# A change to a kernel

A Trainium2 kernel in raw Bass. Each change is traced through the code before it is run; then its result is given, and at the end why.

## The inputs

From the reference program:

~~~python
kernel_name = 'mk_gnn_preln_d1_gnn_r8_0cdbfd'
_drawn_inputs = setup_inputs
def setup_inputs(seed: int=0):
    np.random.seed(seed)
    _w = jnp.asarray
    def _rec_inputs():
        import jax
        import jax.numpy as jnp
        _gk = jax.random.key(seed)
        x = -0.0008691 + 1 * jax.random.normal(jax.random.fold_in(_gk, 1), (6250, 128), jnp.float32)
        _s = jax.random.randint(jax.random.fold_in(_gk, 2), (100000,), 0, 6250, jnp.int32)
        _d = jax.random.randint(jax.random.fold_in(_gk, 3), (100000,), 0, 6250, jnp.int32)
        _loop = jnp.arange(6250, dtype=jnp.int32)
        src = jnp.concatenate([_s, _d, _loop])
        dst = jnp.concatenate([_d, _s, _loop])
        _o = jnp.argsort(dst, stable=True)
        src = src[_o]
        dst = dst[_o]
        return (x, src, dst)
    x, src, dst = _rec_inputs()
    def _L0_gnn_setup():
        import jax, jax.numpy as jnp
        import numpy as np
        N_NODES = 1250
        N_EDGES = 80000
        IN_CH = 128
        OUT_CH = 128
        key = jax.random.key(seed)
        k1, k2, k3, k4 = jax.random.split(key, 4)
        x = jax.random.normal(k1, (N_NODES, IN_CH), dtype=jnp.float32)
        edge_index = jax.random.randint(k2, (2, N_EDGES), 0, N_NODES, dtype=jnp.int64)
        bound = 1.0 / np.sqrt(2 * IN_CH)
        W = jax.random.uniform(k3, (OUT_CH, 2 * IN_CH), dtype=jnp.float32, minval=-bound, maxval=bound)
        b = jax.random.uniform(k4, (OUT_CH,), dtype=jnp.float32, minval=-bound, maxval=bound)
        return {'x': x, 'W': W, 'b': b, 'edge_index': edge_index}
    _L0_gnn_all = _L0_gnn_setup()
    _L0_gnn_in = {k: v for k, v in _L0_gnn_all.items() if k in ('W', 'b')}
    del _L0_gnn_all
    return {'x': x, 'src': src, 'dst': dst, 'L0_gnn_W': _L0_gnn_in['W'], 'L0_gnn_b': _L0_gnn_in['b']}
def setup_inputs(seed=0):
    import zlib
    import numpy as np
    out = dict(_drawn_inputs(seed))
    spreads = {}
    factors = {}
    for name, (base, spread) in spreads.items():
        noise = np.random.default_rng([zlib.crc32(name.encode()), seed]).standard_normal(out[name].shape)
        drawn = base * np.exp(spread * noise) if base else spread * noise
        out[name] = jnp.asarray(drawn.astype(out[name].dtype))
    for name, factor in factors.items():
        out[name] = (out[name] * factor).astype(out[name].dtype)
    return out
~~~

## The kernel

This version passes the check below. Parts that the changes do not touch are left out, as marked.

~~~python
import math
from contextlib import ExitStack
import concourse.bass as bass
from concourse import mybir
P = 128
F32 = mybir.dt.float32
BF16 = mybir.dt.bfloat16
I32 = mybir.dt.int32
I16 = mybir.dt.int16
U8 = mybir.dt.uint8
F8 = mybir.dt.float8e3
U32 = mybir.dt.uint32
# ... lines 13 to 16 left out
LOW = -(2.0 ** 126)
GROUP = 4
STEPS = 8
GATHERS = 4
SLOTS = 6
FLYING = 2
KS = 64
KM = 48
SPAN = 1792
FAR_NODE = 1 << 16
# ... lines 27 to 35 stand in the diff
FINALS_FROM, FINALS_EVERY = 432, 8
LANDING, MARGIN, MOST_STEPS = 4.6, 1.5, 4
JOINS = 2
UNITS = ((0, 4), (4, 7), (7, 10), (10, 13))
PAD = 8190
MOST_AT_ONCE = 616
IS_SELF = -16384
NO_NODE = -9000.0
SPIKE = 1 << 17
# ... lines 45 to 54 stand in the diff
    per_tile, before, upto = 32.0 / 49, g // 2 * 4, min(g // 2 * 4 + 3, 48)
    low, high = per_tile * before, per_tile * upto
    first = max(0, math.floor(low - 2.75 * math.sqrt(low)))
    count = max(8, -(-(math.ceil(high + 2.75 * math.sqrt(high) + 2) - first) // 4) * 4)
    first = min(first, KM - count)
    return first, first + count
def last_halvings(g):
    first, end = window(g)
    n, left = (end - first) // 4, []
# ... lines 64 to 67 left out
def tree_pieces(g):
    first, end = window(g)
    half = (end - first) // 2 * 100
    costs = [0.17 + half * 0.00052, 0.17 + half * 0.00026]
    if g % 2 or g == 24:
# ... lines 73 to 112 stand in the diff
                    issue = max(issue, landed[(b - FLYING) * GATHERS])
                issue += GATHERS * gather
# ... lines 115 to 118 left out
            now += 0.355
            done.append(now)
# ... lines 121 to 127 stand in the diff
    tiles = -(-nodes // P)
# ... lines 129 to 132 left out
    lastj = nodes - lastp * tiles
    hop = -(-edges // (4 * P))
# ... lines 135 to 141 stand in the diff
    chunks = [(a, min(a + 8, full)) for a in range(0, full, 8)]
# ... lines 143 to 150 stand in the diff
    running_max = nc.dram_tensor("running_max", (CT * P, D), F32, kind="Internal").ap()
    src_pad = nc.dram_tensor("src_pad", (edges + 2 * KS,), I32, kind="Internal").ap()
# ... lines 153 to 159 left out
    most = lastp // 16 * 16
    with ExitStack() as ctx:
        def sb(name, shape, dt):
            return ctx.enter_context(nc.sbuf_tensor(name, shape, dt))
        def sem(name):
            return ctx.enter_context(nc.semaphore(name))
# ... lines 166 to 168 left out
        ohs = sb("ohs", [P, 9816], F32)
        hT = sb("hT", [P, tiles * P], F32)
        rows = sb("rows", [P, SLOTS * GATHERS, D], F32)
        maxima = sb("maxima", [P, 2, STEPS, D], F32)
        sorts_mem = sb("sorts_mem", [P, 2, KS, wide], I16)
        S0, S1 = sorts_mem[:, 0, :, :], sorts_mem[:, 1, :, :]
        k2 = sb("k2", [P, KM, wide], I16)
        M = sb("M", [P, tiles, wide], U8)
        idx = sb("idx", [P, CT], I32)
        fresh = sb("fresh", [P, CT], F32)
        nid = sb("nid", [P, tiles], I16)
        under = sb("under", [P, KM], I16)
# ... lines 181 to 188 stand in the diff
        minus_one = sb("minus_one", [P, 1], F32)
# ... lines 190 to 192 left out
        shift = sb("shift", [P, tiles], F32)
# ... lines 194 to 203 left out
        iota_f = sb("iota_f", [P, P], F32)
# ... lines 205 to 227 left out
        tot = sb("tot", [P, wide], F32)
        cnt = sb("cnt", [P, wide], F32)
# ... lines 230 to 237 stand in the diff
            "p (h j d) -> p h j d", h=2, j=GROUP)
# ... lines 239 to 254 left out
        L = ohs[:, 3008:3008 + wide * KS].bitcast(I32).rearrange("p (j k) -> p j k", k=KS)
        L_pairs = ohs[:, 3008:3008 + wide * KS].bitcast(I32).rearrange("p (i k) -> p i k", k=2 * KS)
# ... lines 257 to 271 stand in the diff
        def bank(i):
            return ps[:, i * 512:(i + 1) * 512]
        def run_at(n):
# ... lines 275 to 281 stand in the diff
        smp_in = sem("smp_in")
# ... lines 283 to 291 left out
        dve_step = sem("dve_step")
# ... lines 293 to 299 left out
        win_in = [sem(f"win_in{i}") for i in range(2)]
# ... lines 301 to 307 stand in the diff
        xn_ready = sem("xn_ready")
# ... lines 309 to 317 left out
        less_hi_made = sem("less_hi_made")
# ... lines 319 to 325 stand in the diff
        own_ready = sem("own_ready")
# ... lines 327 to 369 left out
        def loads_of(h):
            a, z, _ = PARTS[h]
# ... lines 372 to 375 left out
        def _(sp):
# ... lines 377 to 387 left out
            sp.dma_start(base[0:most, :, :], x_rows[0:most, :, :]).then_inc(xs_in, 16)
            sp.dma_start(base[most:lastp, :, :], x_rows[most:lastp, :, :]).then_inc(xs_in, 16)
            sp.dma_start(base[lastp:P, 0:lastj, :], x[lastp * tiles:nodes, :][None, :, :]).then_inc(xs_in, 16)
            for g, (a, z) in enumerate(spans):
                sp.wait_ge(near_ready, g + 1)
                sp.dma_start(near_tiles[:, a:z, :], x_nat[:, a:z, :]).then_inc(near_out, 16)
            sp.wait_ge(chk_pad_set, 1)
            sp.dma_start(chk_i[0:chk_p, 0:chk_w], dst.rearrange("(p t) -> p t", t=chk_w)).then_inc(chk_in, 16)
# ... lines 396 to 399 left out
            def winners_store(b):
                a, z = batches[b]
                sp.wait_ge(m_ready, b + 1)
                if b >= 4 and stored[0] < b - 3:
                    sp.wait_ge(m_out[b % 4], 16 * (b // 4))
# ... lines 405 to 408 left out
            def load(t):
                b = t // 2
# ... lines 411 to 417 stand in the diff
                sp.dma_start(oh_bytes[t % OHS], winners[t:t + 1, :].to_broadcast([P, tiles * P])).then_inc(bytes_in[t % OHS], 16)
            def maxima_store(i):
                sp.wait_ge(chain, (i + 1) * STEPS - (i == all_blocks - 1))
# ... lines 421 to 427 stand in the diff
                        left_of_tree = len(tree_pieces(trees_begun - 1))
                    left_of_tree -= 1
# ... lines 430 to 447 left out
            def result_store(g):
                a, z = spans[g]
                sp.wait_ge(final_ready, g + 1)
# ... lines 451 to 466 left out
        def _(act):
# ... lines 468 to 481 left out
            def normalise(g):
# ... lines 483 to 485 left out
                for j in range(*spans[g]):
                    last = nc.scalar.activation(xn[:, g % 2, j - spans[g][0], :], x_nat[:, j, :], ACT.Identity,
# ... lines 488 to 521 left out
            for g, (a, z) in enumerate(spans):
                act.wait_ge(self_made, g + 1)
                nc.scalar.copy(base[:, a:z, :], bank(g % 3)[:, 0:(z - a) * D].rearrange("p (j d) -> p j d", d=D)).then_inc(base_ready, 1)
            for g, (a, z) in enumerate(spans):
                act.wait_ge(own_made, g + 1)
                nc.scalar.copy(acc[:, a * P:z * P], bank(3 + g % 3)[:, 0:(z - a) * P]).then_inc(own_ready, 1)
            def distances(g):
# ... lines 529 to 533 left out
                first, end = window(g)
# ... lines 535 to 537 left out
            def one_hot(t):
# ... lines 539 to 553 stand in the diff
                distances(g)
# ... lines 555 to 619 left out
        def _(pool):
# ... lines 621 to 644 left out
            for h, (a, z, _) in enumerate(PARTS):
                pool.wait_ge(starts_ready, h + 1)
                for j in range(a + a % 2, z, 2):
                    nc.gpsimd.indirect_dma_start(L_pairs[:, j // 2, :], None, src_pad[:, None],
                                                 bass.IndirectOffsetOnAxis(start_i[:, j:j + 1], 0)).then_inc(list_in[h], 16)
            def finals(a, z):
                cap = next(cap for cut, cap in CUTS if z <= cut)
# ... lines 652 to 655 left out
            def stored(blocks):
                for i in (blocks - 1, blocks - 2):
# ... lines 658 to 667 stand in the diff
                    pool.wait_ge(gathered[(b - FLYING) % SLOTS], 16 * gathers_of(b - FLYING))
                for n in range(b * GATHERS, (b + 1) * GATHERS):
                    if is_step(n):
                        nc.gpsimd.indirect_dma_start(
                            rows[:, n % (SLOTS * GATHERS), :], None, near_table[:, :],
                            bass.IndirectOffsetOnAxis(idx[:, n:n + 1], 0)).then_inc(gathered[b % SLOTS], 16)
# ... lines 674 to 692 left out
        def _(pe):
            pe.wait_ge(ident_set, 1)
            pe.wait_ge(below_ready, 4)
            for c in range(4):
                last = nc.tensor.matmul(count_ps, below[:, c, :], ones[:, 0:1], start=c == 0, stop=c == 3)
# ... lines 698 to 701 left out
            def transposes(g):
# ... lines 703 to 706 left out
                for i in range(z - a):
                    last = nc.tensor.transpose(bank(g % 2)[:, i * D:(i + 1) * D], xn[:, g % 2, i, :], ident[:, :])
                last.then_inc(xT_made, 1)
            def near_products(g):
# ... lines 711 to 714 left out
                for j in range(a, z):
                    last = nc.tensor.matmul(bank(2 + g % 2)[:, (j - a) * D:(j - a + 1) * D], hT[:, j * P:(j + 1) * P],
# ... lines 717 to 724 left out
            def whole(g):
# ... lines 726 to 728 left out
                for j in range(a, z):
                    last = nc.tensor.matmul(bank(4 + g % 3)[:, (j - a) * D:(j - a + 1) * D], hT[:, j * P:(j + 1) * P],
# ... lines 731 to 797 left out
        def _(dve):
            own = [0]
            def then(ins):
                own[0] += 1
                ins.then_inc(dve_step, 1)
            def settled():
                dve.wait_ge(dve_step, own[0])
# ... lines 805 to 850 left out
            def statistics(h):
# ... lines 852 to 863 left out
                V.scalar_tensor_tensor(var[:, at], var[:, at], 1.0 / D, std[:, at], ALU.mult, ALU.add).then_inc(var_ready, 1)
            def scales(h):
# ... lines 866 to 869 left out
                V.scalar_tensor_tensor(shift[:, at], twice_mean[:, at], -0.5, rstd[:, at],
                                       ALU.mult, ALU.mult).then_inc(rstd_ready, 1)
            def find(a, z):
                for k in range(a // 8, z // 8):
# ... lines 874 to 880 stand in the diff
                then(V.scalar_tensor_tensor(start[:, at], start[:, at], begin_f[:, 0:1], past[:, at], ALU.add, ALU.max))
                settled()
                then(V.tensor_scalar(start[:, at], start[:, at], float(edges), 0.0, ALU.min, ALU.max))
                settled()
                a, z, _ = PARTS[h]
                V.tensor_copy(start_i[:, a:z], start[:, a:z]).then_inc(starts_ready, 1)
                then(V.tensor_tensor(deg[:, a:z], start[:, a + 1:z + 1], start[:, a:z], ALU.subtract))
# ... lines 888 to 891 left out
            then(V.scalar_tensor_tensor(nid[:, :], has[:, 0:tiles], NO_NODE, tgt_i[:, 0:tiles], ALU.mult, ALU.add))
            dve.wait_ge(look_set, 1)
# ... lines 894 to 907 stand in the diff
            then(V.tensor_tensor(flags[:, 0:1], win[:, WIN - 1:WIN], tgt[:, tiles:wide], ALU.is_lt))
            then(V.scalar_tensor_tensor(flags[:, 11:12], win[:, 0:1], tgt[:, 0:1], is_last[:, :], ALU.is_ge, ALU.mult))
# ... lines 910 to 923 left out
            def check():
                dve.wait_ge(chk_in, 32)
                for u, v in in_parts(0, chk_w + 1):
                    then(V.tensor_copy(chk[0:chk_p, u:v], chk_i[0:chk_p, u:v]))
                yield
                settled()
                gap = chk_i[0:chk_p, 0:chk_w].bitcast(F32)
                then(V.scalar_tensor_tensor(gap, chk[0:chk_p, 1:chk_w + 1], 0.0, chk[0:chk_p, 0:chk_w],
                                            ALU.add, ALU.is_lt, accum_out=flags[0:chk_p, 2:3]))
                yield
                settled()
                then(V.scalar_tensor_tensor(gap, chk[0:chk_p, 1:chk_w + 1], 0.0, chk[0:chk_p, 0:chk_w],
                                            ALU.add, ALU.not_equal, accum_out=flags[0:chk_p, 3:4]))
                yield
            def columns(h):
                a, z, _ = PARTS[h]
                return a, z, (wide if z == tiles else z)
            def lists(h):
                a, z, q = columns(h)
                dve.wait_ge(list_in[h], 16 * loads_of(h))
                for j, place in ((a + a % 2, iota_f), (a + 1 - a % 2, from_end)):
                    n = len(range(j, q, 2))
                    for u, v in in_parts(0, KS, MOST_AT_ONCE // n):
                        then(V.tensor_tensor(S1[:, u:v, j:q:2], place[:, u:v, None].to_broadcast([P, v - u, n]),
                                             deg[:, None, j:q:2].to_broadcast([P, v - u, n]), ALU.is_ge))
                settled()
                for u, v in in_parts(0, KS, MOST_AT_ONCE // (z - a)):
                    then(V.scalar_tensor_tensor(S0[:, u:v, a:z], S1[:, u:v, a:z], float(PAD),
                                                L[:, a + 1:z + 1, :].rearrange("p j k -> p k j")[:, u:v, :], ALU.mult, ALU.max))
                settled()
                for u, v in in_parts(0, KS, 2 * MOST_AT_ONCE // (z - a)):
                    then(V.tensor_tensor(S1[:, u:v, a:z], S0[:, u:v, a:z], nid[:, None, a:z].to_broadcast([P, v - u, z - a]),
                                         ALU.is_equal))
                settled()
                for u, v in in_parts(0, KS, MOST_AT_ONCE // (z - a)):
                    then(V.scalar_tensor_tensor(S0[:, u:v, a:z], S1[:, u:v, a:z], float(IS_SELF), S0[:, u:v, a:z],
                                                ALU.mult, ALU.add))
                settled()
# ... lines 962 to 971 left out
            def sort_step(h, i):
                a, z, q = columns(h)
                settled()
                one, two = ((S0, S1), (S1, S0))[i % 2]
                one, two = one[:, :, a:q], two[:, :, a:q]
                m, d = steps_of_sort[i]
                if d == 0 and m > 2:
                    one = one.rearrange("p (b m) j -> p b m j", m=m)
                    two = two.rearrange("p (b m) j -> p b m j", m=m)
                    lo, hi = slice(0, m // 2), slice(m - 1, m // 2 - 1, -1)
                    then(V.tensor_tensor(two[:, :, lo, :], one[:, :, lo, :], one[:, :, hi, :], ALU.min))
                    then(V.tensor_tensor(two[:, :, hi, :], one[:, :, lo, :], one[:, :, hi, :], ALU.max))
                else:
                    d = max(d, 1)
                    one = one.rearrange("p (b m) j -> p b m j", m=2 * d)
                    two = two.rearrange("p (b m) j -> p b m j", m=2 * d)
                    then(V.tensor_tensor(two[:, :, 0:d, :], one[:, :, 0:d, :], one[:, :, d:2 * d, :], ALU.min))
                    then(V.tensor_tensor(two[:, :, d:2 * d, :], one[:, :, 0:d, :], one[:, :, d:2 * d, :], ALU.max))
            def tile_numbers():
# ... lines 991 to 994 left out
                for u, v in ((0, KM // 2), (KM // 2, KM)):
                    V.tensor_tensor(k2[:, u:v, :], S1[:, u:v, :], tiles_of[:, u:v, :], ALU.add).then_inc(k2_ready, 1)
                dve.wait_ge(k2_ready, 2)
            def loser_flags(h):
# ... lines 999 to 1002 left out
                eq = e1[h][:, 0:KS * n].rearrange("p (k j) -> p k j", k=KS)
# ... lines 1004 to 1010 stand in the diff
                yield
                then(V.memset(ne[:, 0:1, :], 1))
                then(V.memset(eq[:, 0:1, :], 0))
                settled()
# ... lines 1015 to 1021 stand in the diff
                    then(V.tensor_tensor(eq[:, c:e, :], J[:, c - 1:e - 1, :], under[:, c:e, None].to_broadcast([P, e - c, n]),
# ... lines 1023 to 1034 left out
                for u, v in in_parts(0, KS, MOST_AT_ONCE // n):
                    then(V.scalar_tensor_tensor(eq[:, u:v, :], J[:, u:v, :], float(P - 1), eq[:, u:v, :], ALU.is_equal, ALU.max))
# ... lines 1037 to 1093 stand in the diff
                    so_far = shift[:, u - 1:u] if u else 0.0
                    then(V.tensor_tensor_scan(shift[:, u:v], stays[:, u:v], minus_one[:, 0:1].to_broadcast([P, v - u]), so_far,
                                              ALU.add, ALU.max))
                    yield
# ... lines 1098 to 1106 stand in the diff
                then(V.tensor_scalar(flags[:, 5:6], tot[:, n:n + 1], float(CT - first - 1), None, ALU.is_gt))
# ... lines 1108 to 1119 left out
                settled()
# ... lines 1121 to 1138 stand in the diff
                        for u, v in in_parts(s, e, 2 * MOST_AT_ONCE):
                            then(V.tensor_scalar(moves[:, u:v], word[:, u + d:v + d], 1 << (SHIFT_AT + i), None, ALU.bitwise_and))
                    yield
                    for s, e in spots:
                        for u, v in in_parts(s, e):
                            settled()
                            then(V.copy_predicated(word[:, u:v], moves[:, u:v], word[:, u + d:v + d]))
                            if not step:
                                yield
                    if step:
# ... lines 1149 to 1155 stand in the diff
                then(V.tensor_scalar(of_j, done[:, 0:cap], J_AT, 63, ALU.logical_shift_right, ALU.bitwise_and))
                settled()
                then(V.tensor_tensor(fresh[:, at + 1:at + cap], of_j[:, 1:cap], of_j[:, 0:cap - 1], ALU.not_equal))
                if h:
# ... lines 1160 to 1172 stand in the diff
                b, i = n // GATHERS, n // STEPS
# ... lines 1174 to 1179 left out
                if is_step(n):
                    V.scalar_tensor_tensor(run_at(n + 1), run_at(n), fresh[:, n:n + 1],
                                           rows[:, n % (SLOTS * GATHERS), :], ALU.add, ALU.max).then_inc(chain, 1)
            def tree(g):
# ... lines 1184 to 1196 left out
                if g % 2 or g == len(batches) - 1:
                    a = batches[g - g % 2][0]
                    n, places = z - a, quarter
                    dve.wait_ge(y_free, g + 1)
                    for left in last_halvings(g):
# ... lines 1202 to 1204 left out
                        places = left
# ... lines 1206 to 1210 left out
            def verdict():
                settled()
                V.memset(spare[:, 1:2], 0.0).then_inc(flags_ready, 1)
            def disorder_sum():
# ... lines 1215 to 1221 left out
                V.tensor_copy(disorder[:, :], spare[:, 0:1]).then_inc(disorder_ready, 1)
# ... lines 1223 to 1234 left out
            for i in range(len(steps_of_sort)):
# ... lines 1236 to 1268 stand in the diff
                    disorder_sum()
                if name == "tree":
                    if left_of_tree == 0:
                        minima = tree(trees_begun)
                        left_of_tree = len(tree_pieces(trees_begun))
# ... lines 1274 to 1281 left out
            def join(g):
# ... lines 1283 to 1288 left out
                V.tensor_tensor(rowsF[:, a:z, :], rowsF[:, a:z, :], base[:, a:z, :], ALU.add).then_inc(final_ready, 1)
# ... lines 1290 to 1308 left out
~~~

## The check

Each version is built for the chip and then run in the instruction-level simulator with its race detector on. The run must end, and the outputs must be finite and agree with the reference within bounds. A version can fail by a data race, a semaphore race, a deadlock, NaN or inf, wrong values, a read of memory that it has not written, or a refusal by the build. The simulator fills memory that was never written with NaN and refuses most reads of bytes that still belong to an earlier tile.

## Change 1, to the kernel above

~~~diff
--- before.py
+++ after.py
@@ -27,9 +27,9 @@
 LOOK_FROM, LOOK_FROM_STEP = -76, 236
 LOOK_TO, LOOK_TO_STEP = 735, 292
 NEAR_SPAN = LOOK_TO + LOOK_TO_STEP
-PARTS = ((0, 15, 136), (15, 49, 368))
-FIRST_CAP = 192
-LEFT = FIRST_CAP - PARTS[0][2]
+PARTS = ((0, 7, 64), (7, 21, 128), (21, 49, 312))
+LEFT = (0, 40, 64, 0)
+LAST = len(PARTS) - 1
 OHS, AHEAD = 8, 6
 CHUNK = 481
 CUTS = ((36, 400), (44, 472), (47, 496), (49, 504))
@@ -45,10 +45,22 @@
 J_AT = 13
 SHIFT_AT = 19
 J_BIAS = 2
+def steps_before(h):
+    return sum(c for _, _, c in PARTS[:h])
+def places(h):
+    a, z, _ = PARTS[h]
+    return (z - a) * KS + LEFT[h]
+def kept(h):
+    return PARTS[h][2] + LEFT[h + 1]
 def stages(h):
-    a, z, _ = PARTS[h]
-    return ((z - a) * KS + LEFT * h - 1).bit_length()
-FLAG_PIECES, WORD_PIECES = 6, 5
+    return (places(h) - 1).bit_length()
+def in_parts(at, end, most=MOST_AT_ONCE):
+    parts = -(-(end - at) // most)
+    marks = [at + (end - at) * i // parts // 2 * 2 for i in range(parts)] + [end]
+    return list(zip(marks, marks[1:]))
+def stride_of_spots(h, i):
+    d = 1 << i
+    return 2 * d if 2 * d >= 2 * kept(h) or i == stages(h) - 1 else 0
 EARLY_TREES = 6
 TREES_FROM = 2
 def window(g):
@@ -73,40 +85,56 @@
         costs += [0.17 + n * 200 * 0.00052 for n in last_halvings(g)] + [0.4]
     return [("tree", c) for c in costs]
 def schedule():
-    pieces = [("lists", 11.0, 2.2), ("check", 1.1, 1.5), ("check", 1.9, 1.5), ("check", 1.9, 1.5)]
-    pieces += [("sort", 1.42, 1.5)] * 21 + [("tiles", 2.3, 1.7)]
-    pieces += [("flags", cost, 1.8) for cost in (2.05, 2.6, 2.5, 2.5, 1.4)]
-    pieces += [("words", cost, 1.8) for cost in (3.5, 1.2, 1.2, 1.2, 3.0, 1.2, 3.0)]
-    trees = 0
-    for i in range(stages(1)):
-        long = i < stages(1) - 3
-        pieces += [("move", 1.5, 1.5)] + [("move", 0.8, 1.5)] * 4 if long else [("move", 0.8, 1.5), ("move", 1.3, 1.5)]
-        if TREES_FROM <= i < TREES_FROM + EARLY_TREES:
-            pieces += [(name, cost, 1.6) for name, cost in tree_pieces(trees)]
-            trees += 1
-    pieces += [("list", 2.2, 1.4), ("verdict", 0.2, 1.3)]
-    pieces += [("disorder", 0.8, 1.3)]
+    pieces, trees = [], 0
+    for h in range(1, LAST + 1):
+        columns = PARTS[h][1] - PARTS[h][0]
+        share = columns / 34
+        pieces += [("lists", h, 0.6 + 10.8 * share, 2.0)]
+        if h == 1:
+            pieces += [("check", h, 1.1, 1.6), ("check", h, 1.9, 1.6), ("check", h, 1.9, 1.6)]
+        pieces += [("sort", h, 0.3 + 1.14 * share, 1.5)] * 21
+        if h == LAST:
+            pieces += [("tiles", h, 2.3, 1.7)]
+        pieces += [("flags", h, 0.4 + cost * share, 1.7) for cost in (2.0, 2.5, 2.4, 2.4, 1.2)]
+        if h == LAST:
+            pieces += [("words", h, cost, 1.7) for _ in in_parts(0, places(h)) for cost in (1.3,)]
+            pieces += [("words", h, cost, 1.7) for cost in (2.6, 1.2, 2.6)]
+        else:
+            pieces += [("words", h, cost, 1.7) for cost in (2.1, 1.5, 2.0, 1.8)]
+        for i in range(stages(h)):
+            end = places(h) - (1 << i)
+            if stride_of_spots(h, i):
+                pieces += [("move", h, 0.6, 1.5), ("move", h, 1.0, 1.5)]
+            else:
+                pieces += [("move", h, 0.1 + 0.00062 * end, 1.5)]
+                pieces += [("move", h, 0.1 + 0.00128 * (v - u), 1.5) for u, v in in_parts(0, end)]
+            if h == LAST and TREES_FROM <= i < TREES_FROM + EARLY_TREES:
+                pieces += [(name, h, cost, 1.6) for name, cost in tree_pieces(trees)]
+                trees += 1
+        pieces += [("list", h, 2.2, 1.4)]
+    pieces += [("verdict", LAST, 0.2, 1.3), ("disorder", LAST, 0.8, 1.3)]
     for t in range(49):
         for r in range(4):
-            pieces += [("round", (2.15, 1.65, 1.65, 1.65)[r], 1.26)]
+            pieces += [("round", LAST, (2.15, 1.65, 1.65, 1.65)[r], 1.26)]
         if trees < 25:
-            pieces += [(name, cost, 1.3) for name, cost in tree_pieces(trees)]
+            pieces += [(name, LAST, cost, 1.3) for name, cost in tree_pieces(trees)]
             trees += 1
-    first, total = PARTS[0][2], PARTS[0][2] + PARTS[1][2]
+    total = steps_before(LAST + 1)
+    first_of = {steps_before(h): h for h in range(1, LAST + 1)}
     finals = {FINALS_FROM + g * FINALS_EVERY: GROUP for g in range(CUTS[0][0] // GROUP)}
-    now, issue, n, landed, done, listed, steps = 0.0, 0.0, 0, [], [], None, []
-    for name, cost, gather in pieces:
+    now, issue, n, landed, done, listed, steps = 0.0, 0.0, 0, [], [], {}, []
+    for name, h, cost, gather in pieces:
         now += cost
         if name == "list":
-            listed = now
+            listed[h] = now
         here = []
         while n < total and len(here) < MOST_STEPS:
             if len(landed) <= n:
                 b = n // GATHERS
-                if n == first:
-                    if listed is None:
+                if n in first_of:
+                    if first_of[n] not in listed:
                         break
-                    issue = max(issue, listed)
+                    issue = max(issue, listed[first_of[n]])
                 if b >= SLOTS:
                     issue = max(issue, done[(b - SLOTS + 1) * GATHERS - 1] + 0.2)
                 if b >= FLYING:
@@ -121,7 +149,7 @@
             here.append(n)
             n += 1
         steps.append(here)
-    return [name for name, _, _ in pieces], steps, list(range(n, total)), first, total
+    return [(name, h) for name, h, _, _ in pieces], steps, list(range(n, total)), total
 def edgeconv(nc, x, src, dst, W, b, out):
     nodes, D = x.shape
     edges = src.shape[0]
@@ -135,7 +163,7 @@
     WIN = SPAN + hop + 1
     chk_p = 125
     chk_w = edges // chk_p
-    CT = sum(c for _, _, c in PARTS)
+    CT = steps_before(LAST + 1)
     early_groups = CUTS[0][0] // GROUP
     spans = [(a, min(a + GROUP, tiles)) for a in range(0, tiles, GROUP)]
     groups = len(spans)
@@ -143,8 +171,8 @@
     halves = [(0, 24), (24, tiles)]
     batches = [(a, min(a + 2, tiles)) for a in range(0, tiles, 2)]
     rounds = len(UNITS)
-    names, served, rest_steps, first_steps, all_steps = schedule()
-    first_blocks, all_blocks = first_steps // STEPS, all_steps // STEPS
+    names, served, rest_steps, all_steps = schedule()
+    all_blocks = all_steps // STEPS
     assert D == P and tiles == 49 and rest and 0 < lastj and CUTS[-1] == (tiles, CT) and lastp == P - 1
     assert chk_p * chk_w == edges and (4 * P - 1) * hop < edges and UNITS[-1][1] * CHUNK >= nodes
     near_table = nc.dram_tensor("near_table", (tiles * P, D), F32, kind="Internal").ap()
@@ -181,8 +209,8 @@
         over = sb("over", [P, KM], I16)
         last_j = sb("last_j", [P, 1], F32)
         left_count = sb("left_count", [P, 1], F32)
-        left_sb = sb("left", [P, LEFT], I32)
-        left_real_sb = sb("left_real", [P, LEFT], F32)
+        left_sb = [sb(f"left{h}", [P, max(LEFT[h], 1)], I32) for h in range(LAST + 1)]
+        left_real_sb = [sb(f"left_real{h}", [P, max(LEFT[h], 1)], F32) for h in range(LAST + 1)]
         twice_mean = sb("twice_mean", [P, tiles], F32)
         var = sb("var", [P, tiles], F32)
         j_bias = sb("j_bias", [P, tiles], F32)
@@ -230,8 +258,8 @@
         has = sb("has", [P, wide], F32)
         end_f = sb("end_f", [P, tiles], F32)
         end_row = sb("end_row", [P, tiles], I32)
-        flags = sb("flags", [P, 14], F32)
-        flag_s = sb("flag_s", [P, 14], F32)
+        flags = sb("flags", [P, 16], F32)
+        flag_s = sb("flag_s", [P, 16], F32)
         disorder = sb("disorder", [P, 1], I32)
         spare = sb("spare", [P, 4], F32)
         xn = k2[:, :, :].rearrange("p k j -> p (k j)").bitcast(F32)[:, 0:2 * GROUP * D].rearrange(
@@ -257,15 +285,16 @@
         chk_i = ohs[:, 6208:6208 + chk_w + 1].bitcast(I32)
         chk = ohs[:, 7868:7868 + chk_w + 1]
         stats = ohs[:, 9520:9520 + tiles * 6].rearrange("p (j c) -> p j c", c=6)
-        prefix = [ohs[:, 0:960]]
-        picks = [ohs[:, 1920:2880], ohs[:, 2416:4832]]
-        e1 = [ohs[:, 960:1440].bitcast(I16), ohs[:, 4832:6048].bitcast(I16)]
-        e2 = [ohs[:, 1440:1920].bitcast(I16), ohs[:, 6048:7264].bitcast(I16)]
-        z_of_second = PARTS[1][1] - PARTS[1][0]
-        loser_bits = e1[1][:, 0:KS * (z_of_second + 1)].rearrange("p (k j) -> p k j", k=KS)[:, :, 0:z_of_second]
+        prefix = [ohs[:, 448:896], ohs[:, 936:1872]]
+        picks = [ohs[:, 0:448], ohs[:, 0:936], ohs[:, 2416:4832]]
+        e1 = [ohs[:, 896:1120].bitcast(I16), ohs[:, 7144:7592].bitcast(I16), ohs[:, 4832:6048].bitcast(I16)]
+        e2 = [ohs[:, 1120:1344].bitcast(I16), ohs[:, 7592:8040].bitcast(I16), ohs[:, 6048:7264].bitcast(I16)]
+        last_columns = PARTS[LAST][1] - PARTS[LAST][0]
+        loser_bits = e1[LAST][:, 0:KS * (last_columns + 1)].rearrange("p (k j) -> p k j", k=KS)[:, :, 0:last_columns]
         rows_f = rows[:, :, :].rearrange("p t d -> p (t d)")
         second_shift = ohs[:, 0:2416]
         words = [[rows_f[:, i * 1024:(i + 1) * 1024].bitcast(I32) for i in range(3)],
+                 [ohs[:, 1872:2808].bitcast(I32), ohs[:, 2808:3744].bitcast(I32), ohs[:, 6208:7144].bitcast(I32)],
                  [ohs[:, 4832:7248].bitcast(I32), ohs[:, 7264:9680].bitcast(I32), ohs[:, 2416:4832].bitcast(I32)]]
         rowsF = hT[:, :].rearrange("p (j d) -> p j d", d=D)
         ps = ctx.enter_context(nc.psum_tensor("ps", [P, 8 * 512], F32))
@@ -275,7 +304,7 @@
             return maxima[:, n // STEPS % 2, n % STEPS, :]
         wT_ps = bank(7)[:, 0:2 * D]
         count_ps = bank(7)[:, 256:257]
-        flag_ps = bank(7)[:, 0:14]
+        flag_ps = bank(7)[:, 0:16]
         x_pad_set = sem("x_pad_set")
         base_pad_set = sem("base_pad_set")
         chk_pad_set = sem("chk_pad_set")
@@ -301,7 +330,7 @@
         far_ready = sem("far_ready")
         look_set = sem("look_set")
         starts_ready = sem("starts_ready")
-        list_in = [sem(f"list_in{h}") for h in range(2)]
+        list_in = [sem(f"list_in{h}") for h in range(LAST + 1)]
         var_ready = sem("var_ready")
         std_ready = sem("std_ready")
         rstd_ready = sem("rstd_ready")
@@ -319,7 +348,7 @@
         mid_ready = sem("mid_ready")
         less_mid_made = sem("less_mid_made")
         low_ready = sem("low_ready")
-        lists_ready = [sem(f"lists_ready{h}") for h in range(2)]
+        lists_ready = [sem(f"lists_ready{h}") for h in range(LAST + 1)]
         flags_ready = sem("flags_ready")
         flags_made = sem("flags_made")
         own_made = sem("own_made")
@@ -411,7 +440,7 @@
                 if t >= OHS:
                     sp.wait_ge(oh_used, t - OHS + 1)
                 elif t == 3:
-                    sp.wait_ge(lists_ready[1], 1)
+                    sp.wait_ge(lists_ready[LAST], 1)
                 for c in range(stored[0], b + 1):
                     sp.wait_ge(m_out[c % 4], 16 * (c // 4 + 1))
                 stored[0] = max(stored[0], b + 1)
@@ -421,7 +450,7 @@
                 sp.dma_start(running_by_part[:, i * STEPS:(i + 1) * STEPS, :],
                              maxima[:, i % 2, :, :]).then_inc(maxima_out[i % 2], 16)
             trees_begun, left_of_tree, rounds_done = 0, 0, 0
-            for k, name in enumerate(names):
+            for k, (name, _) in enumerate(names):
                 if name == "tree":
                     if left_of_tree == 0:
                         trees_begun += 1
@@ -539,15 +568,15 @@
                 act.wait_ge(bytes_in[t % OHS], 16 * (t // OHS + 1))
                 nc.scalar.activation(oh[t % OHS], oh_bytes[t % OHS], ACT.Abs_reciprocal_sqrt, bias=spike[:, 0:1],
                                      scale=float(SPIKE), saturate=False).then_inc(oh_ready, 1)
-            a, z, _ = PARTS[1]
-            numbers, at = words[1][1], LEFT + (z - a) * KS
+            a, z, _ = PARTS[LAST]
+            numbers, left, at = words[LAST][1], LEFT[LAST], places(LAST)
             act.wait_ge(k2_ready, 2)
             for j in range(a, z):
-                last = nc.scalar.activation(numbers[:, LEFT + (j - a) * KS:LEFT + (j - a + 1) * KS], S1[:, :, j], ACT.Identity,
+                last = nc.scalar.activation(numbers[:, left + (j - a) * KS:left + (j - a + 1) * KS], S1[:, :, j], ACT.Identity,
                                             bias=j_bias[:, j:j + 1])
             last.then_inc(numbers_ready, 1)
             act.wait_ge(losers_known, 2)
-            nc.scalar.activation(picks[1][:, LEFT:at].rearrange("p (j k) -> p j k", k=KS),
+            nc.scalar.activation(picks[LAST][:, left:at].rearrange("p (j k) -> p j k", k=KS),
                                  loser_bits.rearrange("p k j -> p j k"), ACT.Identity, bias=one_step[:, 0:1],
                                  scale=-float(1 << SHIFT_AT)).then_inc(stays_ready, 1)
             for g in range(EARLY_TREES):
@@ -658,10 +687,9 @@
                     pool.wait_ge(maxima_out[i % 2], 16 * stores_until(i))
             pool.wait_ge(near_out, 16 * groups)
             for b in range(all_steps // GATHERS):
-                if b == 0:
-                    pool.wait_ge(lists_ready[0], 1)
-                if b == first_steps // GATHERS:
-                    pool.wait_ge(lists_ready[1], 1)
+                for h in range(LAST + 1):
+                    if b * GATHERS == steps_before(h):
+                        pool.wait_ge(lists_ready[h], 1)
                 if b >= SLOTS:
                     pool.wait_ge(chain, (b - SLOTS + 1) * GATHERS)
                 if b >= FLYING:
@@ -874,7 +902,7 @@
                     look = win[:, max(0, LOOK_FROM + k * LOOK_FROM_STEP):min(LOOK_TO + k * LOOK_TO_STEP, WIN)]
                     then(V.max_index(pos[:, 8 * k:8 * k + 8], tgt[:, 8 * k:8 * k + 8], look))
             def begins(h):
-                at = (slice(0, 16), slice(16, 56))[h]
+                at = (slice(0, 8), slice(8, 24), slice(24, 56))[h]
                 settled()
                 then(V.tensor_tensor(start[:, at], pos[:, at], look_i[:, :, :].rearrange("p g n -> p (g n)")[:, at], ALU.add))
                 settled()
@@ -894,14 +922,16 @@
             dve.wait_ge(win_in[0], 16)
             then(V.tensor_copy(win[:, 0:NEAR_SPAN], win_i[:, 0:NEAR_SPAN]))
             settled()
-            find(0, 16)
+            find(0, 8)
             begins(0)
             statistics(1)
             dve.wait_ge(win_in[1], 16)
             then(V.tensor_scalar(win[:, NEAR_SPAN:WIN], win_i[:, NEAR_SPAN:WIN], fill[:, 0:1], None, ALU.max))
             settled()
-            find(16, 56)
+            find(8, 24)
             begins(1)
+            find(24, 56)
+            begins(2)
             scales(1)
             dve.wait_ge(rstd_ready, 2)
             then(V.tensor_scalar(twice_mean[:, :], nid[:, :], 0.0, None, ALU.is_ge))
@@ -1004,7 +1034,7 @@
                 ne = e2[h][:, 0:KS * n].rearrange("p (k j) -> p k j", k=KS)
                 settled()
                 then(V.scalar_tensor_tensor(std[:, a:z], S1[:, 0, a:z], 0.0, twice_mean[:, a:z], ALU.is_ge, ALU.mult,
-                                            accum_out=flags[:, 9 + h:10 + h]))
+                                            accum_out=flags[:, (9, 10, 14)[h]:(9, 10, 14)[h] + 1]))
                 then(V.tensor_scalar(J, S, 7, None, ALU.logical_shift_right))
                 for u, v in in_parts(1, KS, 2 * MOST_AT_ONCE // n):
                     then(V.tensor_tensor(ne[:, u:v, :], S[:, u:v, :], S[:, u - 1:v - 1, :], ALU.not_equal))
@@ -1015,7 +1045,7 @@
                 if h == 0:
                     dve.wait_ge(limits_set, 1)
                 u, o = closes[0], opens[-1]
-                at = PARTS[0][2] * h
+                at = steps_before(h)
                 far = fresh[:, at:at + o * n // 2].bitcast(I16).rearrange("p (k j) -> p k j", k=o)
                 then(V.tensor_tensor(eq[:, 1:u, :], J[:, 1:u, :], J[:, 0:u - 1, :], ALU.is_equal))
                 for c, e in in_parts(u, KM, 2 * MOST_AT_ONCE // n):
@@ -1037,57 +1067,71 @@
                 yield
                 settled()
                 real = z - a
-                if h:
+                if h == LAST:
                     for u, v in in_parts(0, KS, 2 * MOST_AT_ONCE // real):
                         V.tensor_tensor(loser_bits[:, u:v, :], loser_bits[:, u:v, :], ne[:, u:v, 0:real], ALU.mult).then_inc(losers_known, 1)
                     yield
                     return
-                lin = picks[h][:, LEFT * h:LEFT * h + real * KS].rearrange("p (j k) -> p k j", k=KS)
+                lin = picks[h][:, LEFT[h]:places(h)].rearrange("p (j k) -> p k j", k=KS)
                 for u, v in in_parts(0, KS, MOST_AT_ONCE // real):
                     then(V.tensor_tensor(lin[:, u:v, :], eq[:, u:v, 0:real], ne[:, u:v, 0:real], ALU.mult))
                 yield
-                settled()
-                yield
-            def first_words():
-                a, z, _ = PARTS[0]
-                n, at = z - a, (z - a) * KS
-                pick, r = picks[0][:, 0:at], prefix[0][:, 0:at]
-                settled()
-                then(V.tensor_tensor_scan(r, pick, minus_one[:, 0:1].to_broadcast([P, at]), 0.0, ALU.add, ALU.add))
-                by_j = words[0][0][:, 0:at].rearrange("p (j k) -> p j k", k=KS)
+            def counted_words(h):
+                a, z, steps = PARTS[h]
+                n, left, at = z - a, LEFT[h], places(h)
+                pick, r = picks[h][:, 0:at], prefix[h][:, 0:at]
+                word, shift = words[h][0], words[h][1]
+                if left:
+                    then(V.tensor_copy(pick[:, 0:left], left_real_sb[h][:, :]))
+                    then(V.tensor_copy(word[:, 0:left], left_sb[h][:, :]))
+                settled()
+                for u, v in in_parts(0, at):
+                    so_far = r[:, u - 1:u] if u else 0.0
+                    then(V.tensor_tensor_scan(r[:, u:v], pick[:, u:v], minus_one[:, 0:1].to_broadcast([P, v - u]), so_far,
+                                              ALU.add, ALU.add))
+                    settled()
+                yield
+                by_j = word[:, left:at].rearrange("p (j k) -> p j k", k=KS)
                 sorted_by_j = S1[:, :, a:z].rearrange("p k j -> p j k")
                 number_by_j = iota_f[:, a + J_BIAS:z + J_BIAS, None].to_broadcast([P, n, KS])
                 for u, v in in_parts(0, n, MOST_AT_ONCE // KS):
                     then(V.scalar_tensor_tensor(by_j[:, u:v, :], number_by_j[:, u:v, :], float(1 << J_AT), sorted_by_j[:, u:v, :],
                                                 ALU.mult, ALU.add))
+                then(V.tensor_scalar(cnt[:, 0:n + 1], iota_f[:, 0:n + 1], float(KS), float(left), ALU.mult, ALU.add))
+                if left:
+                    then(V.tensor_scalar(tot[:, 0:1], r[:, left - 1:left], float(left), None, ALU.add))
+                else:
+                    then(V.memset(tot[:, 0:1], 0.0))
+                yield
                 settled()
                 for u, v in in_parts(0, at):
-                    then(V.scalar_tensor_tensor(words[0][1][:, u:v], r[:, u:v], -float(1 << SHIFT_AT), pick[:, u:v],
+                    then(V.scalar_tensor_tensor(shift[:, u:v], r[:, u:v], -float(1 << SHIFT_AT), pick[:, u:v],
                                                 ALU.mult, ALU.mult))
-                then(V.scalar_tensor_tensor(tot[:, 1:n + 1], iota_f[:, 1:n + 1], float(KS), r[:, KS - 1:at:KS], ALU.mult, ALU.add))
-                then(V.memset(tot[:, 0:1], 0.0))
+                then(V.tensor_tensor(tot[:, 1:n + 1], cnt[:, 1:n + 1], r[:, left + KS - 1:at:KS], ALU.add))
+                yield
                 settled()
                 then(V.tensor_tensor(has[:, 0:n], tot[:, 1:n + 1], tot[:, 0:n], ALU.is_gt))
-                then(V.tensor_scalar(flags[:, 4:5], tot[:, n:n + 1], float(FIRST_CAP - 1), None, ALU.is_gt))
-                then(V.tensor_scalar(end_f[:, a:z], tot[:, 1:n + 1], float(FIRST_CAP - 1), None, ALU.min))
-                then(V.tensor_scalar(left_count[:, :], tot[:, n:n + 1], float(PARTS[0][2]), None, ALU.subtract))
-                settled()
+                then(V.tensor_scalar(flags[:, (4, 15)[h]:(4, 15)[h] + 1], tot[:, n:n + 1], float(kept(h) - 1), None, ALU.is_gt))
+                then(V.tensor_scalar(end_f[:, a:z], tot[:, 1:n + 1], float(kept(h) - 1), float(steps_before(h)), ALU.min, ALU.add))
+                then(V.tensor_scalar(left_count[:, :], tot[:, n:n + 1], float(steps), None, ALU.subtract))
                 for u, v in in_parts(0, at):
-                    then(V.tensor_tensor(words[0][0][:, u:v], words[0][0][:, u:v], words[0][1][:, u:v], ALU.bitwise_or))
+                    then(V.tensor_tensor(word[:, u:v], word[:, u:v], shift[:, u:v], ALU.bitwise_or))
+                settled()
                 then(V.tensor_tensor(cnt[:, 0:n], end_f[:, a:z], has[:, 0:n], ALU.mult))
                 settled()
                 then(V.scalar_tensor_tensor(end_row[:, a:z], cnt[:, 0:n], float(P), part_f[:, 0:1].to_broadcast([P, n]),
                                             ALU.mult, ALU.add))
-            def second_words():
-                a, z, _ = PARTS[1]
-                n, at = z - a, (z - a) * KS + LEFT
-                stays, shift = picks[1][:, 0:at], second_shift[:, 0:at]
-                word, numbers = words[1][0], words[1][1]
-                first = PARTS[0][2]
+                yield
+            def last_words():
+                a, z, _ = PARTS[LAST]
+                n, left, at = z - a, LEFT[LAST], places(LAST)
+                stays, shift = picks[LAST][:, 0:at], second_shift[:, 0:at]
+                word, numbers = words[LAST][0], words[LAST][1]
+                first = steps_before(LAST)
                 step = float(1 << SHIFT_AT)
-                then(V.tensor_scalar(stays[:, 0:LEFT], left_real_sb[:, :], -step, step, ALU.mult, ALU.add))
-                then(V.tensor_copy(numbers[:, 0:LEFT], left_sb[:, :]))
-                then(V.tensor_scalar(cnt[:, 0:n], iota_f[:, 1:n + 1], float(KS), float(LEFT), ALU.mult, ALU.add))
+                then(V.tensor_scalar(stays[:, 0:left], left_real_sb[LAST][:, :], -step, step, ALU.mult, ALU.add))
+                then(V.tensor_copy(numbers[:, 0:left], left_sb[LAST][:, :]))
+                then(V.tensor_scalar(cnt[:, 0:n], iota_f[:, 1:n + 1], float(KS), float(left), ALU.mult, ALU.add))
                 dve.wait_ge(stays_ready, 1)
                 settled()
                 for u, v in in_parts(0, at):
@@ -1098,9 +1142,9 @@
                     settled()
                 for u, v in in_parts(0, at):
                     then(V.scalar_tensor_tensor(word[:, u:v], stays[:, u:v], 0.0, shift[:, u:v], ALU.is_equal, ALU.mult))
-                then(V.scalar_tensor_tensor(tot[:, 1:n + 1], shift[:, LEFT + KS - 1:at:KS], -1.0 / step, cnt[:, 0:n],
+                then(V.scalar_tensor_tensor(tot[:, 1:n + 1], shift[:, left + KS - 1:at:KS], -1.0 / step, cnt[:, 0:n],
                                             ALU.mult, ALU.add))
-                then(V.tensor_scalar(tot[:, 0:1], shift[:, LEFT - 1:LEFT], -1.0 / step, float(LEFT), ALU.mult, ALU.add))
+                then(V.tensor_scalar(tot[:, 0:1], shift[:, left - 1:left], -1.0 / step, float(left), ALU.mult, ALU.add))
                 yield
                 settled()
                 then(V.tensor_tensor(has[:, 0:n], tot[:, 1:n + 1], tot[:, 0:n], ALU.is_gt))
@@ -1121,18 +1165,12 @@
                 then(V.scalar_tensor_tensor(end_row[:, a:z], cnt[:, 0:n], float(P), part_f[:, 0:1].to_broadcast([P, n]),
                                             ALU.mult, ALU.add))
                 yield
-            def in_parts(at, end, most=MOST_AT_ONCE):
-                parts = -(-(end - at) // most)
-                marks = [at + (end - at) * i // parts // 2 * 2 for i in range(parts)] + [end]
-                return list(zip(marks, marks[1:]))
             def compact(h):
-                a, z, _ = columns(h)
-                T = (z - a) * KS + LEFT * h
-                cap = PARTS[1][2] if h else FIRST_CAP
+                T, cap = places(h), kept(h)
                 word, moves = words[h][0], words[h][2]
                 for i in range(stages(h)):
                     d = 1 << i
-                    step = 2 * d if 2 * d >= 2 * cap or i == stages(h) - 1 else 0
+                    step = stride_of_spots(h, i)
                     spots = [(s, min(s + cap, T - d)) for s in range(0, T - d, step)] if step else [(0, T - d)]
                     settled()
                     for s, e in spots:
@@ -1149,7 +1187,7 @@
                         yield
             def loser_list(h):
                 cap = PARTS[h][2]
-                at = sum(c for _, _, c in PARTS[:h])
+                at = steps_before(h)
                 done, low, of_j = words[h][0], words[h][1][:, 0:cap], words[h][2][:, 0:cap]
                 settled()
                 then(V.tensor_scalar(low, done[:, 0:cap], (1 << J_AT) - 1, None, ALU.bitwise_and))
@@ -1160,13 +1198,14 @@
                     then(V.tensor_scalar(fresh[:, at:at + 1], of_j[:, 0:1], last_j[:, 0:1], None, ALU.not_equal))
                 else:
                     then(V.memset(fresh[:, at:at + 1], 1.0))
+                if h < LAST:
+                    then(V.tensor_scalar(left_sb[h + 1][:, :], done[:, cap:kept(h)], (1 << SHIFT_AT) - 1, None, ALU.bitwise_and))
+                    then(V.tensor_scalar(left_real_sb[h + 1][:, :], iota_f[:, 0:LEFT[h + 1]], left_count[:, 0:1], None, ALU.is_lt))
+                V.tensor_scalar(idx[:, at:at + cap], low, float(nodes - 1), None, ALU.min).then_inc(lists_ready[h], 1)
+                settled()
+                then(V.tensor_scalar(fresh[:, at:at + cap], fresh[:, at:at + cap], LOW, None, ALU.mult))
+                if h < LAST:
                     then(V.tensor_copy(last_j[:, :], of_j[:, cap - 1:cap]))
-                    then(V.tensor_scalar(left_sb[:, :], done[:, cap:FIRST_CAP], (1 << SHIFT_AT) - 1, None, ALU.bitwise_and))
-                V.tensor_scalar(idx[:, at:at + cap], low, float(nodes - 1), None, ALU.min).then_inc(lists_ready[h], 1)
-                settled()
-                then(V.tensor_scalar(fresh[:, at:at + cap], fresh[:, at:at + cap], LOW, None, ALU.mult))
-                if not h:
-                    then(V.tensor_scalar(left_real_sb[:, :], iota_f[:, 0:LEFT], left_count[:, 0:1], None, ALU.is_lt))
                 dve.wait_ge(lists_ready[h], 1)
                 settled()
             def chain_step(n):
@@ -1236,33 +1275,37 @@
                 sort_step(0, i)
             for _ in loser_flags(0):
                 pass
-            first_words()
+            for _ in counted_words(0):
+                pass
             for _ in compact(0):
                 pass
             loser_list(0)
-            checks, flagging, wording, moving = check(), loser_flags(1), second_words(), compact(1)
-            wordings, sorts, trees_begun, left_of_tree, dense_rounds = 0, 0, 0, 0, 0
-            for k, name in enumerate(names):
+            checks = check()
+            flagging, moving = ([make(h) for h in range(LAST + 1)] for make in (loser_flags, compact))
+            wording = [counted_words(h) for h in range(LAST)] + [last_words()]
+            sorts = [0] * (LAST + 1)
+            last_begun, trees_begun, left_of_tree, dense_rounds = False, 0, 0, 0
+            for k, (name, h) in enumerate(names):
                 if name == "lists":
-                    lists(1)
+                    lists(h)
                 if name == "check":
                     next(checks)
                 if name == "sort":
-                    sort_step(1, sorts)
-                    sorts += 1
+                    sort_step(h, sorts[h])
+                    sorts[h] += 1
                 if name == "tiles":
                     tile_numbers()
                 if name == "flags":
-                    next(flagging)
+                    next(flagging[h])
                 if name == "words":
-                    if wordings == 0:
+                    if h == LAST and not last_begun:
                         dve.wait_ge(near_out, 16 * groups)
-                    next(wording)
-                    wordings += 1
+                        last_begun = True
+                    next(wording[h])
                 if name == "move":
-                    next(moving)
+                    next(moving[h])
                 if name == "list":
-                    loser_list(1)
+                    loser_list(h)
                 if name == "verdict":
                     verdict()
                 if name == "disorder":
~~~

### Trace

1. Hunks in order.
- PARTS becomes three parts, (0,7,64), (7,21,128), (21,49,312). LEFT becomes (0,40,64,0) and LAST is 2.
- New helpers are `steps_before`, `places`, `kept`, `in_parts` and `stride_of_spots`; `stages` is rewritten.
- `schedule` emits (name, h) pairs. CT follows from `steps_before`, and the block count from `schedule`.
- `left_sb` and `left_real_sb` become lists. `flags`, `flag_s` and `flag_ps` widen from 14 to 16.
- `prefix`, `picks`, `e1`, `e2` and `words` are laid out anew in `ohs`; `words[0]` stays in `rows`.
- `list_in` and `lists_ready` get three semaphores each.
- SP waits on `lists_ready[LAST]`. ACT uses LAST offsets. Pool waits on each part's `lists_ready`.
- DVE: `begins`/`find` in three parts, the flag columns, `counted_words`, `last_words`, `compact`, `loser_list`, and the main loop.

2. Counts. `steps_before` gives 0, 64, 192, 504, and CT = 504 matches the last CUTS entry. `places` is 448, 936, 1856; `kept` is 104, 192, 312; `stages` is 9, 10, 11. Parts begin at blocks 0, 16 and 48, all whole multiples of GATHERS, so `if b * GATHERS == steps_before(h)` fires for every part.

3. Does the list loading cover the columns? For h=0, pairs j=0..6 fill L columns 0..7, and `L[:, a + 1:z + 1, :]` reads 1..7. For h=1, pairs 8..20 fill 8..21 and 8..21 are read. For h=2, pairs 22..48 fill 22..49 and 22..49 are read. `begins` computes starts 0..7, 8..23 and 24..55, while `deg` needs indices up to 7, 21 and 49. Covered.

4. Do the new `ohs` regions destroy something live? L starts at 3008, and part 2's first pair sits at 3008 + 22*64 = 4416. `words[1]` takes 1872:2808, 2808:3744 and 6208:7144. The first two touch L only below column 12, which lists(0) and lists(1) have consumed before the words pieces. The third lies on `chk_i` (6208:7859). The three check pieces, which wait `chk_in` at 32, precede the h=1 moves on DVE. `e1[1]` and `e2[1]` are 448 wide, and 64*14 int16 is 448 words. `picks[LAST]` needs 1856 of 2416. These fit.

5. Do the generators yield as often as the pieces ask? `counted_words` yields 4 times against 4 pieces. `last_words` is 4 scan parts plus 3, as scheduled: 1856/616 rounds up to 4. In `compact`, a long stage has 1 + parts pieces, using the same `in_parts` over T-d. `loser_flags` loses one yield on the non-last path; its remaining final yield matches the one that the LAST path takes. The counts agree on the printed lines.

6. `loser_list`, h=0, operand placement. `done, low, of_j = words[h][0], words[h][1][:, 0:cap], words[h][2][:, 0:cap]`, with `words[0] = [rows_f[:, i * 1024:(i + 1) * 1024]...]`. So `of_j` is `rows_f` columns 2048:2112. `rows` is [P, 24, 128], and 2048/128 = 16: `of_j` is the first half of gather slot 16.

7. `loser_list`, h=0, order before and after. Before, `last_j` was copied from `of_j` ahead of the instruction that posts `lists_ready[0]`. Now the order is:
 - `V.tensor_scalar(idx[:, at:at + cap], low, ...).then_inc(lists_ready[h], 1)`
 - `settled()`, then the in-place scaling of `fresh`
 - `then(V.tensor_copy(last_j[:, :], of_j[:, cap - 1:cap]))`
 The copy reads `rows_f` column 2111, slot 16 column 63, after the semaphore has been posted. For h=1 the later place avoids overwriting `last_j` while the `fresh[:, at:at + 1]` comparison may still read it. For h=0 it leaves a read of `rows` behind the release.

8. What does Pool wait for before writing slot 16? `near_out` comes first, from SP stores that do not depend on this copy. Trip b=0 waits `lists_ready[0]` at 1, which the idx instruction meets. Trip b=1 adds no wait. Trip b=2 waits `gathered[0]`, and b=3 waits `gathered[1]`. Trip b=4, with n=16..19, waits `gathered[2]`, and since 4 < SLOTS there is no `chain` wait. Gather n=16 writes `rows[:, 16, :]`, all 128 columns, on every partition.

9. Is there any other edge from the copy to that gather? The copy increments `dve_step` only, and `settled()` waits for it on DVE alone. The closing `dve.wait_ge(lists_ready[h], 1)` also holds only DVE. `chain` first appears for Pool at b=6. The waits on `gathered` come from DMA completions of gathers 0..11, which depend on `idx` and not on the copy. Engines run independently and are ordered only by semaphores, as the Trainium skill's architecture overview states. Nothing orders the DVE read against the DMA write.

10. Would the time gap serve as protection? Two rounds of gathers must land before b=4, while the copy follows two short DVE instructions, so the copied value would very probably still be right. That is timing, not order, and a detector working from semaphores sees the unordered pair.

11. Are other reads of `words[0]` late? `left_sb[1]` reads `done[:, 64:104]` (slot 0), but before the idx instruction. `left_real_sb` uses `iota_f` and `left_count`, both outside `rows`. `low` is read by the idx instruction itself. Only the `last_j` copy is late. For h=1, `words[1]` is in `ohs`, where these gathers do not write.

12. Flag columns: h=2 writes column 14 and h=1 writes column 15, within 16; `flag_ps` ends far below `count_ps` at 256. The lines that clear and consume `flags` are left out, so no finding rests there.

13. Weighing. Layout, counts and waits elsewhere hold on the printed lines. The definite fault is the moved `last_j` copy: it reads slot 16 of `rows` after `lists_ready[0]`, while gather 16 may write it, with no semaphore between. The forecast is a data race, met early in the first part's gathers; the values themselves would likely have come out right.

Verdict before the run: it fails with a data race (chance of passing: 7 in 100).

### Result

The version failed with a data race.

~~~text
RaceCondition: Single-core race (core 0)
WRITE(rows) without proper synchronization with prior op READ(rows) which is DVE instruction #240, but this WRITE is only synchronized with DVE instructions through #238. The current op is SDMA packets on SWDGE queue 0 (qPoolDynamic) engines 0,1,2,3,4,5,6,7,8,9,10,11,12,13,14,15 (#43 on engine 0).
Prior Instruction I-6217 : DVE TensorCopy out=[dt.float32@last_j_set:[[1, 128], [1, 1]]] in=[dt.int32@rows_set+2111:[[3072, 128], [1, 1]]]  update:S[dve_step]++1
Current Instruction I-1078 :  PL DMACopy out=[dt.float32@rows_set+2048:[[3072, 128], [1, 128]]] in=[dt.float32@near_table_set:[[128, 6272], [1, 128]], dt.int32@idx_set+16:[[504, 128], [1, 1]], R[Pool_last_index_1076]] queue=qPoolDynamic mode=Copy oob_is_err=True cce_op=AluOpType.bypass single_packet=False ant_dge_precooked=False  update:S[gathered4]+=16
~~~

## Trying a fix

Step 7 found this fault. DVE #240 reads `rows` at 2111 through `last_j`'s copy. The gather with `idx` column 16 writes from 2048, ordered after DVE #238 only. The copy must precede the `lists_ready[h]` release, yet follow the comparison that reads the old `last_j`.

~~~diff
--- before.py
+++ after.py
@@ -1202,9 +1202,9 @@
                     then(V.tensor_scalar(left_sb[h + 1][:, :], done[:, cap:kept(h)], (1 << SHIFT_AT) - 1, None, ALU.bitwise_and))
                     then(V.tensor_scalar(left_real_sb[h + 1][:, :], iota_f[:, 0:LEFT[h + 1]], left_count[:, 0:1], None, ALU.is_lt))
+                    settled()
+                    then(V.tensor_copy(last_j[:, :], of_j[:, cap - 1:cap]))
                 V.tensor_scalar(idx[:, at:at + cap], low, float(nodes - 1), None, ALU.min).then_inc(lists_ready[h], 1)
                 settled()
                 then(V.tensor_scalar(fresh[:, at:at + cap], fresh[:, at:at + cap], LOW, None, ALU.mult))
-                if h < LAST:
-                    then(V.tensor_copy(last_j[:, :], of_j[:, cap - 1:cap]))
                 dve.wait_ge(lists_ready[h], 1)
                 settled()
~~~

The last read of `words[0]` now precedes the `idx` instruction in DVE order, as it did before the change, so the release covers it. The added `settled()` keeps the h=1 comparison ahead of the overwrite of `last_j` and waits only for DVE's own increments, so it cannot deadlock. What remains is a second fault that the early stop hid, perhaps in the shared `ohs` regions, the shorter parts' counts or the flag columns beyond 13. Chance of passing: 72 in 100.

The patched version passed the check.

The run confirms that copying `last_j` before the post clears the race; it was not run on a chip. The patch cures the fault and gives up the copy's overlap with Pool's first gathers. No run tested the added `settled()` alone, so its need is unproven. The forecast's "The last read of `words[0]` now precedes the `idx` instruction" is false: that instruction itself reads `low`, in `words[0][1]`, and its own increment covers the read.

## Why change 1 failed

A semaphore post on a compute instruction covers that instruction and the compute instructions before it on its queue, not a later read. The rule comes from the code and the message; the Trainium skill's overview page says engines synchronise only through semaphores, so a chip has no ordering either. A wrong `last_j` could corrupt `fresh` at the part boundary, though the time gap makes that unlikely (not run). Before the change, the `last_j` copy stood ahead of the post.

The trace in hindsight. The forecast was right. Steps 6 to 9 decided it.

Step 10 is false in "Two rounds of gathers must land before b=4": the waits at b=2, 3 and 4 require blocks 0, 1 and 2, three rounds, gathers 0 to 11, as step 9 counts. Step 1 lists `in_parts` among the new helpers, but the change only moves it out of `edgeconv`.

Step 5's "4 scan parts plus 3" rests partly on left-out lines: only two yields after the scan loop are printed. The printed lines of `loser_flags` show only three yields on each path for its five pieces, so that count rests on left-out lines as well. Step 5 is therefore false in "The counts agree on the printed lines". The patched version leaves those pieces alone and passed, so the result settles that doubt and the one about flag columns in step 12, as far as the check reaches.

To carry over. When a change moves a read of a scratch view past the instruction that posts a semaphore, find which buffer the view aliases and whether the consumer released by that semaphore writes it before any later wait covers the read.
